# A change to a kernel

A Trainium2 kernel in raw Bass. Each change is traced through the code before it is run; then its result is given, and at the end why.

## The inputs

From the reference program:

~~~python
kernel_name = 'mk_perceiver_d1_seqx_r2_40a6de'
~~~

The reference program's inputs, by name, type and shape:

~~~text
x: float32 [4, 128, 512]
ctx_1024: float32 [4, 2048, 512]
L0_xattn_Wq: float32 [512, 512]
L0_xattn_bq: float32 [512]
L0_xattn_Wk: float32 [512, 512]
L0_xattn_bk: float32 [512]
L0_xattn_Wv: float32 [512, 512]
L0_xattn_bv: float32 [512]
L0_xattn_Wo: float32 [512, 512]
L0_xattn_bo: float32 [512]
L0_attn_Wq: float32 [512, 512]
L0_attn_Wk: float32 [512, 512]
L0_attn_Wv: float32 [512, 512]
L0_attn_Eq: float32 [129, 32]
L0_attn_Ek: float32 [129, 32]
L0_attn_Ev: float32 [129, 32]
L0_ffn_Wq: float32 [512, 512]
L0_ffn_bq: float32 [512]
L0_ffn_Wk: float32 [512, 512]
L0_ffn_bk: float32 [512]
L0_ffn_Wv: float32 [512, 512]
L0_ffn_bv: float32 [512]
L0_ffn_Wp: float32 [512, 512]
L0_ffn_bp: float32 [512]
L0_ffn_Wr: float32 [15, 512]
L0_ffn_br: float32 [15]
L0_ffn_Ws: float32 [2, 512]
L0_ffn_bs: float32 [2]
L0_ffn_temperature: float32 [16, 1, 1]
L0_ffn_query_embedding: float32 [16, 1, 32]
~~~

## The kernel

This version passes the check below. Parts that the changes do not touch are left out, as marked.

~~~python
from contextlib import ExitStack
import concourse.bass as bass
import numpy as np
from concourse import mybir
F32 = mybir.dt.float32
F32R = mybir.dt.float32r
ACT = mybir.ActivationFunctionType
ALU = mybir.AluOpType
AX = mybir.AxisListType
P = 128
B = 4
D = 512
C = D // P
H = 16
HD = D // H
J = P // HD
G = B * C
SK = 2048
T = SK // P
# ... lines 20 to 24 left out
WIN = P + LB - 1
ROWS = J * WIN
RUN = ROWS - LB + 1
PITCH = ROWS + LB + 4
GROUP = B * LB * PITCH - LB
SIDE = B * LB
SLOT = 1272
NROUND = 4 * C
SLOTS = 6
SCALE = float(HD) ** -0.5
def program(nc, a, out):
    with ExitStack() as ctx:
        def sb(name, shape, dt=F32):
            return ctx.enter_context(nc.sbuf_tensor(name, shape, dt))
        def sem(name):
            return ctx.enter_context(nc.semaphore(name))
        x_res = sb("x_res", [P, B, D])
        with ExitStack() as first:
            q_t = first.enter_context(nc.sbuf_tensor("q_t", [P, C, D], F32))
            late = first.enter_context(nc.sbuf_tensor("late", [P, 2, D], F32))
            acc = first.enter_context(nc.sbuf_tensor("acc", [P, 2, D], F32))
            odd_hi = first.enter_context(nc.sbuf_tensor("odd_hi", [P, C, D], F32R))
            odd_lo = first.enter_context(nc.sbuf_tensor("odd_lo", [P, C, D], F32R))
        blocks = sb("blocks", [P, G, J, P])
        with ExitStack() as head:
            head.enter_context(nc.sbuf_tensor("head_raw", [P, B * H, P], F32))
            wq_hi = head.enter_context(nc.sbuf_tensor("wq_hi", [P, C, D], F32R))
            wq_lo = head.enter_context(nc.sbuf_tensor("wq_lo", [P, C, D], F32R))
            xq_hi = head.enter_context(nc.sbuf_tensor("xq_hi", [P, C, D], F32R))
            xq_lo = head.enter_context(nc.sbuf_tensor("xq_lo", [P, C, D], F32R))
        s_buf = sb("s_buf", [P, 2, B * H, P])
        raw = sb("raw", [P, C, D])
        x_hi = sb("x_hi", [P, C, D], F32R)
        x_lo = sb("x_lo", [P, C, D], F32R)
        w_hi = sb("w_hi", [P, 2, C, D], F32R)
        w_lo = sb("w_lo", [P, 2, C, D], F32R)
        k_t = sb("k_t", [P, C, D])
        v_buf = sb("v_buf", [P, 2, B, D])
        extra = sb("extra", [P, 4096])
        bv_all = extra[:, 512:1024]
        bo_all = extra[:, 1024:1536]
        raw_odd = extra[:, 2048:4096].rearrange("p (c n) -> p c n", c=C)
        ev_rel = extra[:, :].rearrange("p (l d) -> p l d", d=HD)
        bias3 = extra[:, 0:3 * D].rearrange("p (n e) -> p n e", n=3)
        ident = sb("ident", [P, P])
        m_all = sb("m_all", [P, P])
        r_all = sb("r_all", [P, P])
        tab = sb("tab", [P, 3, 2 * P])
        cols = sb("cols", [P, 4, C])
        q_add = sb("q_add", [P, C])
        stats = sb("stats", [P, B, 6])
        mean_var = sb("mean_var", [P, B, 2])
        rstd = sb("rstd", [P, B])
        temp = sb("temp", [P, H + C])
        soft = sb("soft", [P, 3, H + C])
        rmax = sb("rmax", [P, B * H])
        rsum = sb("rsum", [P, B * H])
        rinv = sb("rinv", [P, B * H])
        w_gate = sb("w_gate", [P, C, HD])
        b_gate = sb("b_gate", [P, NG])
        gate = sb("gate", [P, B, NG])
        gtmp = sb("gtmp", [P, B, 8])
        eps = gtmp[:, 0, 7:8]
        top8 = sb("top8", [P, B, 8])
        ps = ctx.enter_context(nc.psum_tensor("ps", [P, 8, 512], F32))
        def half(n, lo, hi):
            return s_buf[:, n, lo:hi, :].rearrange("p (c a) q -> p c (a q)", a=4)
        pieces = s_buf[:, :, :, :].rearrange("p n (e a) q -> p n e (a q)", e=8)
        ctx_parts = ((x_hi, x_lo), (odd_hi, odd_lo))
        def v_of(t):
            return v_buf[:, t % 2]
        projections = []
        for n in range(C * T + 3):
            if n < C * T:
                projections.append(("K",) + divmod(n, C))
            if n >= 3:
                projections.append(("V",) + divmod(n - 3, B))
        def k_step(t, i):
            return projections.index(("K", t, i))
        def v_step(t, b):
            return projections.index(("V", t, b))
        POOL_PIECES = 6
        AHEAD = 4
        SUMMED = 3
# ... lines 109 to 114 stand in the diff
        def q_bank(hg):
            return (4, 6, 7, 4)[hg]
        def v_bank(t, b):
            if t == T - 1 and b in (1, 3):
                return 4
            return 6 if t == 0 or (t, b) == (1, 0) else 0
        OUT_BANKS = (4, 5, 0, 1)
        THIRD_BANKS = (7, 4, 5, 6)
        LN_BANKS = (2, 3, 6, 7)
        def av_bank(t, w):
            if w % 2 == 0:
                return 6 + w // 2
            return 4 if t + 2 < T else 2 + w // 2
        def piece(t, p, n=1):
            return pieces[:, t % 2, p:p + n, :]
        y_ln0, y_ln = v_buf[:, 1], v_buf[:, 0]
        def ln_bank(k, b):
            return (b, LN_BANKS[b], (4, 5, 6, 0)[b])[k]
        def ln_source(k, b):
            return (x_res[:, b, :], ps[:, OUT_BANKS[b], :], ps[:, b, :])[k]
        wq_raw, wk_raw, wv_raw = (half(0, 16 * n, 16 * n + 16) for n in range(3))
        pos_w = tab[:, 2, :]
        k_lb = v_buf[:, 0].rearrange("p b n -> p (b n)").rearrange("p (h l b) -> p h l b", h=C, b=B)
        q_lb = k_t[:, :, :].rearrange("p h (l b) -> p h l b", b=B)
        def q_rows(hg):
            spare, at = (extra, B * ROWS) if hg < 2 else (flat, 6 * B * ROWS)
            return spare[:, at + hg % 2 * D:at + hg % 2 * D + D]
        def k_rows(hg):
            return v_buf[:, 1, hg, :]
        def by_row(t):
            return t.rearrange("p l b -> p b l")
        scratch = nc.dram_tensor("rel_scratch", (2, C, LG * GROUP), F32, kind="Internal").ap()
        ring = blocks[:, :].rearrange("p g j q -> p (g j q)")
        flat = s_buf[:, :, :, :].rearrange("p n h q -> p (n h q)")
        def staged(n):
            base = (n + 2) % SLOTS * SLOT
            return ring[:, base:base + 2 * ROWS].rearrange("p (g j w) -> p g j w", g=2, j=J)
        def slot_landed(engine, *slots):
            for slot in slots:
                n = (slot - 2) % SLOTS
                engine.wait_ge(s[f"rel_out_{n}"], 32 * len(range(n, NROUND, SLOTS)))
        def rows_of(t):
            return t.rearrange("p (b r) -> p b r", b=B)
        def rk_part(u):
            return rows_of(flat[:, u * B * ROWS:(u + 1) * B * ROWS])
        def rq_part(u):
            slot = u % 3
            if slot == 2:
                return rows_of(extra[:, 0:B * ROWS])
            return rows_of(flat[:, (C + slot) * B * ROWS:(C + slot + 1) * B * ROWS])
        def heads(t):
            return t.rearrange("p b (j w) -> p b j w", j=J)[:, :, :, 0:P]
        lg_all = flat[:, 0:G * ROWS].rearrange("p (u b j w) -> p u b j w", u=C, b=B, j=J)[:, :, :, :, 0:P]
        def lg(u):
            return flat[:, u * B * ROWS:(u + 1) * B * ROWS].rearrange("p (n w) -> p n w", w=WIN)[:, :, 0:P]
        ev_rows = v_buf[:, 1]
        def per_head(t, b):
            return t[:, :].rearrange("p (c b j o) -> p b c j o", c=C, b=B, o=1)[:, b].broadcast_to([P, C, J, HD])
        def by_head(t):
            return t.rearrange("p (c j d) -> p c j d", c=C, j=J)
        q3 = s_buf[:, 1, 0:16, :].rearrange("p (b a) n -> p b (a n)", b=B)
        sq3 = s_buf[:, 1, 16:32, :].rearrange("p (b a) n -> p b (a n)", b=B)
        q3_t = s_buf[:, 1, 32:48, :].rearrange("p (c a) n -> p c (a n)", c=C)
        r3 = ps[:, THIRD_BANKS[3], 0:B * H]
        SUMS = 2
        def lg3(u):
            return s_buf[:, 0, u * H:(u + 1) * H, :]
        def probs_t(u):
            return blocks[:, u * B:(u + 1) * B]
        names = """x_in_0 x_in_1 x_in_2 x_in_3 wq_in wk_in wv_in cols_in bv_in bo_in tab_in ctx_in_0 ctx_in_1 ctx_hi ctx_lo wq_split xq_split wkv_hi wkv_lo wraw_in wodd_in wsplit_hi wsplit_lo wo_lo wq2_lo
            tab_mul ones_done pos_psum pos_done x_hi_done x_lo_done small_in
            ident_done stats_done mv_done eps_done std_done rstd_done ln_done tr_done q_psum qadd_done qblk_done xb_done
            kv_psum kv_evac v_ready s_psum s_evac max_done m_steps m_done sub_dve sub_pool exp_done
            sum_done z_steps r_done attn_dve attn_pool av_first av_done late_evac acc_done
            wo_psum x1_done
            zero_done wkb_ev_in kf_evac kr_evac qr_evac q2_psum q2_evac k2_psum v2_psum v2_evac rel_psum rq_evac rk_evac
            rel_out_0 rel_out_1 rel_out_2 rel_out_3 rel_out_4 rel_out_5
            rq_in_0 rq_in_1 rq_in_2 rq_in_3 rk_in_0 rk_in_1 rk_in_2 rk_in_3
            lg_psum lg_done max2 sub2 exp2 sum2 rinv2
            at_psum at_done v2_dve av2 av2_evac av2_t av2_mul av2_done ev2 ev_t ev_mul x2_psum x2_done
            soft_dve soft_act
            ctxb_b3_in xp_done
            q3_psum q3_bias q3_sq q3_ss q3_rt q3_rsp qe_done q3_done q3t_psum q3t_act q3t_dve k3_psum k3_evac v3_psum v3_done
            lg3_psum max3 sub3 exp3 sum3 r3_done rb_psum ot3_done at3_psum at3_done av3 ot3_evac ot3_hi ot3_lo
            g_psum g_rows g_bias g_sub g_exp g_top g_steps y_psum fin_done out_done""".split()
        s = {n: sem(n) for n in names}
        block = ctx.enter_context(nc.Block())
        WEIGHTS = [("Wo1", "kv_psum", k_step(T - 1, C - 1) + 1), ("Wk2", "kv_psum", 8 * T), ("Wq2", "wo_psum", B), ("Wv2", "k2_psum", C),
                   ("Wq3", "q2_psum", C), ("Wk3", "v2_psum", B), ("Wv3", "q3_psum", B), ("Wp3", "k3_psum", C)]
        @block.sync
        def _(sp):
            def load(dst, src, name):
                sp.dma_start(dst, src).then_inc(s[name], 16)
            first, rest = slice(0, C // 2), slice(C // 2, C)
            load(wk_raw[:, first], a["Wk1"][:, first], "wk_in")
            load(raw[:, first], a["ctxT"][0][:, first], "ctx_in_0")
            for b in range(B):
                load(x_res[:, b, :], a["x"][b], f"x_in_{b}")
            load(wk_raw[:, rest], a["Wk1"][:, rest], "wkb_ev_in")
            load(raw[:, rest], a["ctxT"][0][:, rest], "ctxb_b3_in")
            load(wq_raw, a["Wq1"], "wq_in")
            load(cols[:], a["cols"], "cols_in")
            load(tab[:, :, 0:2 * P - 1], a["RelTab"], "tab_in")
            load(wv_raw, a["Wv1"], "wv_in")
            load(bv_all, a["bv1"].partition_broadcast(P), "bv_in")
            load(bo_all, a["bo1"].partition_broadcast(P), "bo_in")
            def ctx_load(t):
                if t >= 2:
                    sp.wait_ge(s["ctx_hi"], C * (t - 1))
                    sp.wait_ge(s["ctx_lo"], C * (t - 1))
                load(raw_of(t), a["ctxT"][t], f"ctx_in_{t % 2}")
            ctx_load(1)
            load(temp[:, 0:H], a["temp"].partition_broadcast(P), "small_in")
            load(temp[:, H:H + C], a["temp_rows"], "small_in")
            load(w_gate[:], a["Wg"], "small_in")
            load(b_gate[:], a["bg"].partition_broadcast(P), "small_in")
            for t in range(2, T):
                ctx_load(t)
            def weight_load(n):
# ... lines 234 to 242 stand in the diff
                kind = n // 2 % 2
                sp.wait_ge(s["rk_evac" if kind else "rq_evac"], n // 4 * 2 + n % 2 + 1)
                first = (n // 4 + kind * C) * LG * GROUP + 4 * (n % 2) * GROUP
                for side in range(2):
                    dst = bass.AP(scratch.tensor, first + side * GROUP, [[PITCH, SIDE], [2 * GROUP, 2], [1, ROWS]])
                    src = staged(n)[side * SIDE:(side + 1) * SIDE]
                    load(dst, src.rearrange("p g j w -> p g (j w)"), f"rel_out_{n % SLOTS}")
            def rel_load(kind, u):
                for n in (4 * u + 2 * kind, 4 * u + 2 * kind + 1):
# ... lines 252 to 257 stand in the diff
                weight_load(n)
            for n in range(4):
                rel_store(n)
            for u in range(C):
                if u == 3:
                    sp.wait_ge(s["lg_psum"], 1)
                rel_load(0, u)
                if u < C - 1:
                    rel_store(4 * u + 4)
                    rel_store(4 * u + 5)
                rel_load(1, u)
                if u < C - 1:
                    rel_store(4 * u + 6)
                    rel_store(4 * u + 7)
            weight_load(4)
            sp.wait_ge(s["lg_psum"], 3)
            load(ev_rel, a["EvRel"], "wkb_ev_in")
            weight_load(5)
            sp.wait_ge(s["ev2"], 4)
            load(bias3, a["bias3"].rearrange("(o n) e -> o n e", o=1).broadcast_to([P, 3, D]), "ctxb_b3_in")
            weight_load(6)
            weight_load(7)
            for b in range(B):
                sp.wait_ge(s["fin_done"], b + 1)
                sp.dma_start(out[b], x_res[:, b, :]).then_inc(s["out_done"], 16)
            sp.wait_ge(s["out_done"], 16 * B)
        @block.tensor
        def _(pe):
            mm = nc.tensor.matmul
            PARTS = ((0, 0), (0, 1), (1, 0))
            x_parts, w_parts = (x_hi, x_lo), (w_hi, w_lo)
            def transposes(y, k, b):
                pe.wait_ge(s["ln_done"], B * k + b + 1)
                for c in range(C):
                    last = nc.tensor.transpose(ps[:, ln_bank(k, b), c * P:(c + 1) * P], y[:, b, c * P:(c + 1) * P], ident[:])
                last.then_inc(s["tr_done"], 1)
            def proj_t(slot, bank, done, hg, low_ready=None, x_parts=x_parts):
                for n, (u, v) in enumerate(PARTS):
                    if n == 2 and low_ready is not None:
                        pe.wait_ge(s[low_ready[0]], low_ready[1])
                    for c in range(C):
                        last = mm(ps[:, bank, :], w_parts[v][:, slot, c, hg * P:(hg + 1) * P], x_parts[u][:, c, :],
                                  start=n + c == 0, stop=n == 2 and c == C - 1)
                last.then_inc(done, 1)
            def proj_half(slot, bank, done, hg, k):
                terms = [(u, v, c) for u, v in PARTS for c in range(C)]
                for u, v, c in terms[6 * k:6 * k + 6]:
                    last = mm(ps[:, bank, :], w_parts[v][:, slot, c, hg * P:(hg + 1) * P], x_parts[u][:, c, :],
                              start=(u, v, c) == terms[0], stop=(u, v, c) == terms[-1], skip_group_check=True)
                if k == 1:
                    last.then_inc(done, 1)
            def proj_n(slot, bank, done, b, x_parts=x_parts, low_ready=None):
                for n, (u, v) in enumerate(PARTS):
                    if n == 2 and low_ready is not None:
                        pe.wait_ge(s[low_ready[0]], low_ready[1])
                    for c in range(C):
                        last = mm(ps[:, bank, :], x_parts[u][:, c, b * P:(b + 1) * P], w_parts[v][:, slot, c, :],
                                  start=n + c == 0, stop=n == 2 and c == C - 1)
                last.then_inc(done, 1)
            def residual_in(b):
                if b == 0:
                    pe.wait_ge(s["xb_done"], 1)
                    pe.wait_ge(s["kv_evac"], 8 * T)
                elif b == 1:
                    pe.wait_ge(s["attn_dve"], T + 2)
                mm(ps[:, OUT_BANKS[b], :], ident[:], x_res[:, b, :], start=True, stop=False, skip_group_check=True)
            def out_term(b, c, u, v, last):
                return mm(ps[:, OUT_BANKS[b], :], ctx_parts[1][u][:, c, b * P:(b + 1) * P], w_parts[v][:, 0, c, :],
                          start=False, stop=last, skip_group_check=True)
            FIRST_OUT = (0, 2, 3)
            def out_first():
                pe.wait_ge(s["x_hi_done"], C + 1)
                pe.wait_ge(s["wo_lo"], 1)
                for b in FIRST_OUT:
                    for u, v in PARTS[:2]:
                        out_term(b, 0, u, v, False)
            def out_rest(b):
                for c in range(C):
                    if b == 0 and c > 0:
                        pe.wait_ge(s["x_hi_done"], C + c + 1)
# ... lines 338 to 351 left out
            def weight_ready(n):
                pe.wait_ge(s["wsplit_lo"], n)
# ... lines 354 to 371 left out
            def project_v(t, b, products=slice(0, 3 * C)):
# ... lines 373 to 378 left out
                elif (t, b) == (T - 1, 3):
                    pe.wait_ge(s["kv_evac"], v_step(t, 1) + 1)
                elif v_bank(t, b) == 4:
                    pe.wait_ge(s["kv_evac"], v_step(t, b))
                elif v_bank(t, b) == 6:
# ... lines 384 to 409 left out
            def attend(t, w):
# ... lines 411 to 416 left out
                elif w < 3:
# ... lines 418 to 433 left out
                last.then_inc(s["av_done"], 1)
            def head_sums(n):
                for p in range(n):
                    pe.wait_ge(s["exp_done"], 8 * (T - 1) + p + 1)
                    for u in range(2):
                        last = mm(ps[:, 1, :], ident[:], piece(T - 1, p)[:, 0, u * D:(u + 1) * D], start=p + u == 0,
# ... lines 440 to 444 left out
            def first_keys(k, n):
# ... lines 446 to 449 left out
                elif v:
# ... lines 451 to 459 left out
            def query(hg, n):
# ... lines 461 to 469 left out
                elif v:
# ... lines 471 to 588 left out
            def relative(n):
                hg, kind, part = n // 4, n // 2 % 2, n % 2
                rows_lb, table = (q_lb, 0) if kind else (k_lb, 1)
                if n == 0:
                    pe.wait_ge(s["x1_done"], B)
                elif n % 4 in (1, 2):
# ... lines 595 to 597 left out
                if part == 0:
                    pe.wait_ge(s["q2_evac" if kind else "kf_evac"], hg + 1)
# ... lines 600 to 635 left out
            def attention_t(u, batches=range(B)):
# ... lines 637 to 641 left out
                elif u == 2:
                    pe.wait_ge(s["v2_evac"], 3)
                elif u == C - 1:
# ... lines 645 to 781 left out
                                  skip_group_check=True)
                last.then_inc(s["lg3_psum"], 1)
            def attention3_t(u, batches=range(B)):
                pe.wait_ge(s["exp3"], u + 1)
                for b in batches:
                    if u == 0:
                        pe.wait_ge(s["v3_done"], b + 1)
                    else:
                        pe.wait_ge(s["at3_done"], B * (u - 1) + b + 1)
                    for j in range(J):
                        last = nc.tensor.transpose(ps[:, THIRD_BANKS[b], j * P:(j + 1) * P], lg3(u)[:, b * J + j, :], ident[:])
                    last.then_inc(s["at3_psum"], 1)
            def values3_sum(u):
                if u == 0:
                    pe.wait_ge(s["v3_done"], B)
                    pe.wait_ge(s["sub3"], C)
                pe.wait_ge(s["at3_done"], B * (u + 1))
                for b in range(B):
                    for j in range(J):
                        h = u * J + j
                        last = mm(ps[j * HD:(j + 1) * HD, b, u * P:(u + 1) * P], v_buf[:, 1, b, h * HD:(h + 1) * HD],
                                  probs_t(u)[:, b, j, :], start=u == 0, stop=u == C - 1, skip_group_check=True)
                    if u == C - 1:
                        last.then_inc(s["av3"], 1)
            def gates():
                pe.wait_ge(s["ot3_done"], B)
                for hg in range(C):
                    for b in range(B):
                        last = mm(ps[b * HD:(b + 1) * HD, THIRD_BANKS[0], 0:P], w_gate[:, hg, :],
                                  k_t[:, b, hg * P:(hg + 1) * P], start=hg == 0, stop=hg == C - 1, skip_group_check=True)
                last.then_inc(s["g_psum"], 1)
            def gates_t():
                pe.wait_ge(s["g_rows"], 1)
                nc.tensor.transpose(ps[:, THIRD_BANKS[1], 0:P], r_all[:], ident[:]).then_inc(s["g_psum"], 1)
            def final(b):
                if b == 0:
                    weight_ready(7)
                pe.wait_ge(s["ot3_hi"], b + 1)
                out_proj(1, b, s["y_psum"], b, low_ready="ot3_lo")
            keys3(0)
            keys3(1)
            queries3_t()
            keys3(2)
            logits3(0)
            keys3(3)
            values3(0)
            logits3(1)
            values3(1)
            values3(2)
            logits3(2)
            values3(3)
            attention3_t(0, range(B - 1))
            logits3(3)
            attention3_t(0, range(B - 1, B))
            attention3_t(1)
            attention3_t(2)
            values3_sum(0)
            values3_sum(1)
            attention3_t(3)
            values3_sum(2)
            values3_sum(3)
            for b in range(B):
                pe.wait_ge(s["r3_done"], b + 2)
                for hg in range(C):
                    last = nc.tensor.transpose(ps[:, THIRD_BANKS[b], hg * P:(hg + 1) * P], v_buf[:, 0, b, hg * P:(hg + 1) * P],
                                               ident[:])
                last.then_inc(s["rb_psum"], 1)
            pe.wait_ge(s["small_in"], 64)
            final(0)
            gates()
            final(1)
            gates_t()
            final(2)
            final(3)
        @block.scalar
        def _(act):
            copy = nc.scalar.copy
            def ln_std(k, b):
                act.wait_ge(s["mv_done"], B * k + b + 1)
                nc.scalar.activation(rstd[:, b:b + 1], mean_var[:, b, 1:2], ACT.Sqrt, bias=eps).then_inc(s["std_done"], 1)
            def weight_hi(n):
                if n == 1:
                    act.wait_ge(s["wodd_in"], 16)
                else:
                    act.wait_ge(s["wraw_in"], 16 * max(n, 1))
                act.wait_ge(s[WEIGHTS[n][1]], WEIGHTS[n][2])
                copy(w_hi[:, n % 2], weight_raw(n)).then_inc(s["wsplit_hi"], 1)
            def ctx_split(t, b):
                if b == 0:
                    act.wait_ge(s[f"ctx_in_{t % 2}"], 16 * (t // 2) + 16)
                if t >= 2:
                    act.wait_ge(s["kv_psum"], v_step(t - 2, b) + 1)
                rows = slice(b * P, (b + 1) * P)
                copy(ctx_parts[t % 2][0][:, :, rows], raw_of(t)[:, :, rows]).then_inc(s["ctx_hi"], 1)
            def k_copy(t, i):
                act.wait_ge(s["kv_psum"], k_step(t, i) + 1)
                if t > 0:
                    act.wait_ge(s["s_psum"], C * (t - 1) + i + 1)
                nc.scalar.activation(k_t[:, i, :], ps[:, k_bank(t, i), :], ACT.Identity,
                                     bias=cols[:, 1, i:i + 1]).then_inc(s["kv_evac"], 1)
            def v_copy(t, b):
                act.wait_ge(s["kv_psum"], v_step(t, b) + 1)
                if t >= 2 and b == 0:
                    act.wait_ge(s["av_first"], t - 1)
                elif t >= 2:
                    act.wait_ge(s["av_done"], C * (t - 1))
                copy(v_of(t)[:, b, :], ps[:, v_bank(t, b), :]).then_inc(s["kv_evac"], 1)
            def s_copy(t, w):
                act.wait_ge(s["s_psum"], C * t + w + 1)
                if t >= 2:
                    act.wait_ge(s["av_done"], C * (t - 2) + (3 if t == T - 1 and w == 2 else 2 * (w // 2) + 2))
                for u in range(2):
                    copy(piece(t, 2 * w + u).rearrange("p e (u n) -> p (e u) n", u=2),
                         ps[:, 2 * u:2 * u + 2, :]).then_inc(s["s_evac"], 1)
            def late_copy(t, w):
                act.wait_ge(s["av_done"], C * t + (4 if t == T - 3 and w == 3 else w))
                if t >= 2:
                    act.wait_ge(s["acc_done"], 2 * (t - 2) + w // 2 + 1)
                copy((late if t > 0 else acc)[:, w // 2, :], ps[:, av_bank(t, w), :]).then_inc(s["late_evac"], 1)
            def exp(t, p):
                if p < 6:
                    act.wait_ge(s["sub_dve"], 3 * t + p // 2 + 1)
                else:
                    act.wait_ge(s["sub_pool"], t + 1)
                nc.scalar.activation(piece(t, p), piece(t, p), ACT.Exp).then_inc(s["exp_done"], 1)
            act.wait_ge(s["eps_done"], 1)
            nc.scalar.activation(gtmp[:, 1, 7:8], eps, ACT.Sqrt).then_inc(s["eps_done"], 1)
            act.wait_ge(s["eps_done"], 2)
            def first_weight_hi(k, name):
                part = slice(2 * k, 2 * k + 2)
                act.wait_ge(s[name], 16)
                copy(w_hi[:, 0, part], wk_raw[:, part]).then_inc(s["wkv_hi"], 1)
            def first_ctx_hi(k, name):
                act.wait_ge(s[name], 16)
                for c in (2 * k, 2 * k + 1):
                    copy(x_hi[:, c, :], raw[:, c, :]).then_inc(s["ctx_hi"], 1)
            def query_hi(b):
                act.wait_ge(s["tr_done"], b + 1)
                copy(xq_hi[:, :, b * P:(b + 1) * P],
                     ps[:, ln_bank(0, b), :].rearrange("p (c q) -> p c q", c=C)).then_inc(s["x_hi_done"], 1)
            def query_copy(hg):
                act.wait_ge(s["q_psum"], hg + 1)
                nc.scalar.activation(q_t[:, hg, :], ps[:, q_bank(hg), :], ACT.Identity, bias=q_add[:, hg:hg + 1],
                                     scale=SCALE).then_inc(s["qblk_done"], 1)
            first_weight_hi(0, "wk_in")
            first_ctx_hi(0, "ctx_in_0")
            ln_std(0, 0)
            ln_std(0, 1)
            first_weight_hi(1, "wkb_ev_in")
            ln_std(0, 2)
            first_ctx_hi(1, "ctxb_b3_in")
            ln_std(0, 3)
            query_hi(0)
            query_hi(1)
            act.wait_ge(s["wq_in"], 16)
            copy(wq_hi[:, 0:2], wq_raw[:, 0:2]).then_inc(s["wq_split"], 1)
            query_hi(2)
            query_hi(3)
            act.wait_ge(s["cols_in"], 16)
            act.wait_ge(s["ln_done"], B)
            for hg in range(C):
                k_copy(0, hg)
            act.wait_ge(s["qadd_done"], 1)
            query_copy(0)
            ctx_split(1, 0)
            ctx_split(1, 1)
            act.wait_ge(s["wkv_lo"], 3)
            for w in range(1, C):
# ... lines 950 to 1012 left out
            for c in range(C):
                act.wait_ge(s["av_done"], C * (T - 1) + c + 1)
# ... lines 1015 to 1146 left out
        def _(pool):
# ... lines 1148 to 1167 left out
            def weight_lo(n):
                pool.wait_ge(s["wsplit_hi"], n + 1)
                pool.tensor_tensor(w_lo[:, n % 2], weight_raw(n), w_hi[:, n % 2], ALU.subtract).then_inc(s["wsplit_lo"], 1)
            def out_weight_lo(c):
                pool.wait_ge(s["wsplit_hi"], 1)
# ... lines 1173 to 1197 left out
            bo = bo_all.rearrange("p (o e) -> p o e", o=1).broadcast_to([P, B, D])
            pool.tensor_tensor(x_res[:], x_res[:], bo, ALU.add).then_inc(s["xb_done"], 1)
            for t in range(T):
                if 1 <= t < T - 1:
                    normalise(t - 1)
                elif t == T - 1:
# ... lines 1204 to 1225 left out
            pool.wait_ge(s["wraw_in"], 16 * 2)
            pool.wait_ge(s[WEIGHTS[2][1]], WEIGHTS[2][2])
            pool.tensor_copy(w_hi[:, 0], raw[:]).then_inc(s["wsplit_hi"], 1)
            pool.wait_ge(s["wsplit_hi"], 3)
            pool.tensor_tensor(w_lo[:, 0, 0:2], raw[:, 0:2], w_hi[:, 0, 0:2], ALU.subtract).then_inc(s["wsplit_lo"], 1)
# ... lines 1231 to 1243 left out
            bp = bias3[:, 2:3, :].broadcast_to([P, B, D])
# ... lines 1245 to 1249 left out
        def _(dve):
# ... lines 1251 to 1423 left out
            dve.wait_ge(s["wsplit_hi"], 3)
# ... lines 1425 to 1636 left out
def kernel(**inputs):
# ... lines 1638 to 1644 left out
    arrays = {
        "x": f["x"],
        "ctxT": f["ctx_1024"].reshape(B, T, P, C, P).transpose(1, 4, 3, 0, 2).reshape(T, P, C, D),
        "Wq1": chunks(f["L0_xattn_Wq"]), "Wk1": chunks(f["L0_xattn_Wk"]), "Wv1": chunks(f["L0_xattn_Wv"]),
        "Wo1": chunks(f["L0_xattn_Wo"]), "bv1": f["L0_xattn_bv"], "bo1": f["L0_xattn_bo"],
        "cols": np.stack([f["L0_xattn_bq"], f["L0_xattn_bk"], f["L0_ffn_bk"],
                          f["L0_ffn_query_embedding"].reshape(D)]).reshape(4, C, P).transpose(2, 0, 1),
# ... lines 1652 to 1658 left out
        "Wg": chunks(np.concatenate([f["L0_ffn_Wr"], f["L0_ffn_Ws"], np.zeros((HD - NG, D), np.float32)]).T),
# ... lines 1660 to 1666 left out
    aps = {k: nc.dram_tensor("in_" + k, v.shape, mybir.dt.from_np(v.dtype), kind="ExternalInput").ap()
           for k, v in arrays.items()}
    out = nc.dram_tensor("out", (B, P, D), F32, kind="ExternalOutput").ap()
# ... lines 1670 to 1672 left out
~~~

## The check

Each version is built for the chip and then run in the instruction-level simulator with its race detector on. The run must end, and the outputs must be finite and agree with the reference within bounds. A version can fail by a data race, a semaphore race, a deadlock, NaN or inf, wrong values, a read of memory that it has not written, or a refusal by the build. The simulator fills memory that was never written with NaN and refuses most reads of bytes that still belong to an earlier tile.

## Change 1, to the kernel above

~~~diff
--- before.py
+++ after.py
@@ -109,6 +109,9 @@
         def raw_of(t):
             return raw_odd if t % 2 else raw[:]
         def weight_raw(n):
+            if n == 3:
+                at = (C - 1) * B * ROWS
+                return s_buf[:, :, :, :].rearrange("p n h q -> p (n h q)")[:, at:at + C * D].rearrange("p (c n) -> p c n", c=C)
             return raw_odd if n == 1 else raw[:]
         def k_bank(t, i):
             return 4 + i if t == 0 else 4
@@ -234,9 +237,11 @@
                 if n < 2:
                     sp.wait_ge(s["ctx_hi"], C * (T - 1 + n))
                     sp.wait_ge(s["ctx_lo"], C * (T - 1 + n))
+                elif n == 3:
+                    sp.wait_ge(s["av_done"], C * T)
                 else:
                     sp.wait_ge(s["wo_lo" if n == 2 else "wsplit_lo"], C if n == 2 else n - 1)
-                if n == 3:
+                if n == 4:
                     sp.wait_ge(s["wq2_lo"], 1)
                 load(weight_raw(n), a[WEIGHTS[n][0]], "wodd_in" if n == 1 else "wraw_in")
             def rel_store(n):
@@ -252,6 +257,8 @@
                     sp.wait_ge(s[f"rel_out_{n % SLOTS}"], 32 * (n // SLOTS + 1))
                 first = (u + kind * C) * LG * GROUP + LB - 1
                 rows = bass.AP(scratch.tensor, first, [[B * PITCH - 1, P], [PITCH, B], [1, RUN]])
+                if kind and u == C - 1:
+                    sp.wait_ge(s["wsplit_lo"], 3)
                 dst = rk_part(u) if kind else rq_part(u)
                 load(dst[:, :, 0:RUN], rows, f"rk_in_{u}" if kind else f"rq_in_{u}")
             for n in range(4):
~~~

### Trace

1. Hunks in order.
 - `weight_raw(3)` becomes a 2048-element slice of flat `s_buf`, starting at `(C-1)*B*ROWS`, instead of `raw`.
 - In `weight_load`, n=3 now waits only for `av_done` at `C*T`, and the `wq2_lo` wait moves from n=3 to n=4.
 - `rel_load(1, C-1)` gains a wait for `wsplit_lo` at 3.
 - The completion semaphore of load 3 stays `wraw_in`.

2. Addresses. J = 4. `SLOT = 1272` fits `2*ROWS` with ROWS = 572 (WIN 143, LB 16; the line setting LB is left out). So at = 3*2288 = 6864, and the slice is [6864, 8912). Flat `s_buf` holds 2*64*128 = 16384 elements, so it is in bounds. `rk_part(3)` is [6864, 9152) and contains the slice. `rq_part` slots 0 and 1 start at 9152 and 11440; `q_rows` for hg 2 and 3 start at 13728. The only overlap among these staging areas is with `rk_part(3)` (and `lg(3)`, which has the same base).

3. Is `s_buf` free when load 3 writes it? Pieces are 1024 elements, so the slice covers the end of piece 6 and all of piece 7 of half 0 (t=14) and part of piece 0 of half 1 (t=15). `last.then_inc(s["av_done"], 1)` ends each `attend`, so C*T = 64 marks the last attention product. `head_sums` reads exponentials that precede the normalised values which those products consume. The attention bodies are partly left out; the printed order gives no overlap. The value 64 is reachable: `act.wait_ge(s["av_done"], C * (T - 1) + c + 1)` also reaches 64 at c=3.

4. Can the relative rows overwrite weight 3 too soon? `rel_load(1, 3)` waits for `wsplit_lo` 3. The increments are one per weight: n=1 gives 1, the Pool half of weight 2 gives 2, weight 3 gives 3, consistent with `weight_ready(n)`. `weight_lo(3)` waits for `wsplit_hi` 4, so the high part has been read by then. That closes the overwrite in `rk_part(3)`.

5. Does the new wait hang? Weight 3 is gated by `("Wv2", "k2_psum", C)`, the second-stage key projections, which precede the logits needing `rk_in_3`. SP has already issued load 3 by then. The call positions of the split of weight 3 are left out; nothing printed closes a cycle.

6. Is `raw` safe for load 4? n=4 waits for `wsplit_lo` at n-1 = 3, past weight 2's Pool half, and for `wq2_lo` 1, the other half. This closes: moving the wait to n=4 is right, since `raw` now goes from weight 2 straight to weight 4.

7. Completion counts. `wraw_in` receives 16 each from loads 0, 2, 3, 4 and on. The consumer waits are 16 for weight 0, `pool.wait_ge(s["wraw_in"], 16 * 2)` for weight 2, and `16 * max(n, 1)` = 48 for weight 3. Before the change, load 3 waited for `wsplit_lo` 2, which Pool raises only after its wait at 32, so load 2 had landed before load 3 was issued. Does anything still order them?

8. SP now issues load 2 after `wo_lo` 4, then waits for `av_done` 64, then issues load 3. `wo_lo` comes from splitting weight 0, so load 0 (16) has landed. `av_done` comes from first-stage attention, whose printed operands do not include Wq2. PE first needs weight 2 for the second queries, behind `("Wq2", "wo_psum", B)` and the splits. No printed line makes 64 depend on load 2 landing.

9. So loads 2 and 3 may be in flight together on one semaphore. From 16, increments from load 3, or parts of both, can bring it to 32 while part of `raw` still awaits load 2. The Trainium skill's DMA page warns of exactly this: two DMAs in flight sharing a semaphore let the wait pass before the earlier one has fully landed, and one issuing queue gives no completion order. Pool's wait at 32 can thus be met by different increments; `pool.tensor_copy(w_hi[:, 0], raw[:])` would then read unlanded bytes.

10. Does another wait cover weight 2? Pool also waits for `WEIGHTS[2]`, `wo_psum` 4, which comes from Wo1 products and says nothing about the load. The later `wsplit_hi` 3 follows the copy itself. Weight 1 is separate on `wodd_in`. The wait at 48 needs all three loads and is sound.

11. Weighing. The buffer reuse in `s_buf` and `raw` is guarded. The count on `wraw_in` is not: dropping load 3's wait for weight 2's split removed the only printed order between two increments of one semaphore. In a typical run load 2 lands well before, so values may be right, but a detector of unordered increments should object. A data race on `raw` is the consequence, ranked second. The forecast is a semaphore race on `wraw_in` at the wait for 32.

Verdict before the run: it fails with a semaphore race (chance of passing: 10 in 100).

### Result

The version failed with a semaphore race.

~~~text
SemaphoreRace: Pool (I-7960) waits for semaphore $119 wraw_in >= 32, which can be met by SP (I-120) (incremented it to 32) and also by SP (I-122) (incremented it to 48): on hardware the wait may pass after either.
~~~

## Trying a fix

Step 9 found it: on `wraw_in`, Pool's wait for 32 (I-7960) can be met by load 2 (I-120) or load 3 (I-122, to 48). SP must see 32 before load 3. ACT's `wsplit_hi` increment for weight 3 likewise lost its printed order behind Pool's; a wait restores it.

~~~diff
--- before.py
+++ after.py
@@ -240,4 +240,5 @@
                 elif n == 3:
                     sp.wait_ge(s["av_done"], C * T)
+                    sp.wait_ge(s["wraw_in"], 16 * 2)
                 else:
                     sp.wait_ge(s["wo_lo" if n == 2 else "wsplit_lo"], C if n == 2 else n - 1)
@@ -873,4 +874,6 @@
                     act.wait_ge(s["wraw_in"], 16 * max(n, 1))
                 act.wait_ge(s[WEIGHTS[n][1]], WEIGHTS[n][2])
+                if n == 3:
+                    act.wait_ge(s["wsplit_hi"], n)
                 copy(w_hi[:, n % 2], weight_raw(n)).then_inc(s["wsplit_hi"], 1)
             def ctx_split(t, b):
~~~

Load 3's increments now follow the 32 that Pool counts, and load 3 still need not wait for weight 2's split. ACT's wait for 3 repeats a dependency that the original had through load 3, so it should add no cycle. The remaining risk is a second fault in left-out lines: a reader of the reused `s_buf` bytes, or a cycle through `rel_load(1, 3)` and its wait for `wsplit_lo` 3. Chance of passing: 77 in 100.

The patched version passed the check.

The run with both waits no longer reports the race, and by the printed code it is SP's wait at 32 that orders load 3 after the increments which Pool counts; the patched version was not run on a chip. It cures the fault, and gives up the overlap of loads 2 and 3 in flight. The patch was not run without ACT's wait on `wsplit_hi`, so the need for that wait is unproven: the call of `weight_hi(3)` and the second-stage order on PE are left out.

## Why change 1 failed

An increment that a wait did not count is safe when it is ordered after that wait or after the increments which it counted. Load 3's was ordered after neither. Before the change, `wsplit_lo` 2 supplied the first order. The rule on two loads sharing one semaphore is on the Trainium skill's DMA page; a chip could therefore read a partly landed `raw`.

The trace in hindsight. Step 9 decided it, resting on steps 7 and 8. Step 11 weighed the lost order for `wraw_in` alone; the same wait had also put ACT's `wsplit_hi` increment for weight 3 behind Pool's for weight 2, and whether another left-out line keeps that order is not shown. Recounted: ROWS is 4*143 = 572, so the slice is 6864 to 8912, and `av_done` reaches 4*16 = 64. Step 2's LB = 16 was inferred (two sides of `SIDE = B * LB` make P), as the line setting it is left out. Steps 3 and 5 rested partly on left-out attention and split lines. The patched version keeps the buffer reuse, so the slice of `s_buf`, the `av_done` wait and the wait in `rel_load` survive the check; this settles the hang doubt of step 5 there. The data race on `raw`, ranked second as a consequence, goes with the same repair.

To carry over. When a DMA load's issue wait is relaxed so that it may run earlier, check whether the old wait also kept its increments apart from an earlier load on the same semaphore. If so, and no other order remains, order the later load after the consumer's wait or after the earlier load's landing, or give it another semaphore and recount every consumer's value.
